# A change to a kernel

A Trainium2 kernel in raw Bass. Each change is traced through the code before it is run; then its result is given, and at the end why.

## The inputs

From the reference program:

~~~python
kernel_name = 'mk_metaformer_d1_conv_nchw512_r4_ecfa96'
~~~

The reference program's inputs, by name, type and shape:

~~~text
x: float32 [4, 128, 16, 16]
L0_conv_norm_g: float32 [128]
L0_conv_norm_b: float32 [128]
L0_conv_in_proj_w: float32 [128, 32]
L0_conv_conv_w: float32 [64, 4]
L0_conv_conv_b: float32 [64]
L0_conv_x_proj_w: float32 [34, 64]
L0_conv_dt_proj_w: float32 [64, 2]
L0_conv_dt_proj_b: float32 [64]
L0_conv_A_log: float32 [64, 16]
L0_conv_D_param: float32 [64]
L0_conv_out_proj_w: float32 [32, 64]
L0_conv_proj_w: float32 [128, 128]
L0_conv_proj_b: float32 [128]
L0_conv_skip_scale: float32 [1]
L0_ffn_router_w: float32 [16, 128]
L0_ffn_gate_w: float32 [16, 128, 256]
L0_ffn_up_w: float32 [16, 128, 256]
L0_ffn_down_w: float32 [16, 256, 128]
~~~

## The kernel

This version passes the check below. Parts that the changes do not touch are left out, as marked.

~~~python
from contextlib import ExitStack
import numpy as np
import concourse.bass as bass
from concourse import mybir
P = 128
BATCH, C, T = 4, 128, 256
CHUNKS, DM, DI = 4, 32, 64
PAIRS = CHUNKS // 2
NS = 16
RANK = 2
TAPS = 4
E, F = 16, 256
FH = F // P
N = PAIRS * T
BLK = T // P
LN2 = float(np.log(2.0))
EPS_IN, EPS = 1e-6, 1e-5
LOG1P_SCALE = 0.28174741
QUAD1 = (1.267423225, 1.1272176987)
QUAD2 = (-0.77120759, 2.0020381392)
ROOT = float(np.sqrt(LOG1P_SCALE))
STEPS = BATCH * NS
FIRST = 28
ITEMS = BATCH * E
BESIDE = STEPS - FIRST
LAG = 2
BY_PE = 2 * NS
BC_RING = 6
G_RING = 4
U_RING = HC_RING = 4
H_RING = 3
LAST_C2 = FIRST - 2
BESIDE_STEPS = {"DVE": {1: "gated", 4: "norm", 6: "tokens", 7: "top", 8: "mix"},
                "PE": {1: "out", 2: "var", 4: "centre", 5: "var_t", 7: "logits", 8: "turn", 9: "x1"},
                "ACT": {1: "sq", 2: "rstd", 4: "sq_t", 5: "rstd_t", 7: "exp", 8: "gates", 9: "x1", 10: "spread"}}
BESIDE_ITEMS = {"DVE": {0: "gated", 3: "norm", 6: "tokens", 7: "top", 8: "mix"},
                "PE": {0: "total", 1: "out", 2: "var", 4: "centre", 5: "var_t", 7: "logits", 9: "turn", 10: "x1",
                       11: "skip_D"},
                "ACT": {1: "sq", 2: "rstd", 4: "sq_t", 5: "rstd_t", 8: "exp", 9: "gates", 10: "x1"}}
BESIDE_TAIL = {"DVE": {0: "gated", 2: "norm", 4: "tokens", 5: "top", 6: "mix"},
               "PE": {0: "total", 1: "out", 2: "var", 3: "centre", 4: "var_t", 5: "logits", 7: "turn", 8: "x1"},
               "ACT": {1: "sq", 2: "rstd", 3: "sq_t", 4: "rstd_t", 6: "exp", 7: "gates", 8: "x1", 9: "spread"}}
F32, F32R, U32 = mybir.dt.float32, mybir.dt.float32r, mybir.dt.uint32
ALU, ACT = mybir.AluOpType, mybir.ActivationFunctionType
COLS = {}
_at = 0
for _name, _width in (("norm_g", 1), ("norm_b", 1), ("proj_b", 1), ("skip", 1), ("conv_w", TAPS), ("conv_b", 1),
                      ("D", 1), ("dt_b", 1), ("A_log", NS), ("in_x", P), ("in_z", P), ("bc", P), ("dt_in", P),
# ... lines 49 to 51 left out
NPACK = _at
def build(nc, x, params, gate_w, up_w, down_w, out):
    with ExitStack() as ctx:
        def sb(name, shape, dt=F32):
            return ctx.enter_context(nc.sbuf_tensor(name, shape, dt))
        bank = [ctx.enter_context(nc.psum_tensor(f"bank{i}", [P, N], F32)) for i in range(8)]
        R, H = 4, 7
        STATE_SUM = (5, 6, 6, 6)
        def da_bank(k):
            return k % 2 if k < FIRST else 0
        def c_bank(k):
            return (2, 3)[k % 2] if k < LAST_C2 else 3
        def gate_bank(n):
            return (2, 1)[n % 2]
        def up_bank(n):
            return 5 if n < BESIDE else (5, 0)[n % 2]
        def sum_bank(b):
            return 3 if b < BATCH - 1 else 7
        def before(bank_of, k):
            return max((j + 1 for j in range(k) if bank_of(j) == bank_of(k)), default=0)
        X = sb("X", [P, BATCH, T])
# ... lines 73 to 78 left out
        ident = sb("ident", [P, P])
        M = sb("M", [P, P])
        wprep = sb("wprep", [P, 3, P])
        skip_w = sb("skip_w", [P, P])
        proj_w = sb("proj_w", [P, P])
        centred_w = sb("centred_w", [P, P])
        D_w = sb("D_w", [P, P])
        bias = sb("bias", [P, 1])
        bias_c = sb("bias_c", [P, 1])
        shift = sb("shift", [P, 1])
        iota_e = sb("iota_e", [P, BLK, E])
        A = sb("A", [P, NS])
        unit = sb("unit", [P, 2 * NS])
        xm = sb("xm", [P, BATCH, T])
        sq = sb("sq", [P, BATCH, T])
        chk = sb("chk", [P, BATCH, T])
        xc = sb("xc", [P, BATCH, N])
# ... lines 96 to 98 left out
        L = sb("L", [P, BLK, E])
        top = sb("top", [P, BLK, 8])
# ... lines 101 to 105 left out
        CE = sb("CE", [E, BATCH, T])
        Gs = sb("Gs", [P, G_RING, N])
        xs = sb("xs", [P, 2, N])
# ... lines 109 to 111 left out
        hc = sb("hc", [P, HC_RING, N])
# ... lines 113 to 116 left out
        with ExitStack() as rows_ctx:
            BC_rows = rows_ctx.enter_context(nc.sbuf_tensor("BC_rows", [4 * NS, BATCH, N], F32))
        C_rows = sb("C_rows", [P, BATCH, N], F32R)
        BC_far = nc.dram_tensor("BC_far", (BATCH, 4 * NS, N), F32, kind="Internal").ap()
        CE_far = nc.dram_tensor("CE_far", (BATCH, E // 2, N), F32, kind="Internal").ap()
        var_in_w = xc[:, 0, 0:P]
        part = sq[:, 0:2, :].rearrange("p b t -> p (b t)")
        tn = xm
# ... lines 125 to 128 left out
        def half(buf, i):
            return buf[:, 2 * i:2 * i + 2, :].rearrange("p b t -> p (b t)")
        eps_in, eps, zero, rest_row, quad1, quad2 = (cst[:, i:i + 1] for i in range(6))
        def p(name):
            a, b = COLS[name]
            return par[:, a:b]
        names = ("x_in0 x_in1 par_in wg_in wu_in wd_in mean_c const0 const1 ident0 ident_r M_r D_w_r rest0 unit0 unit1 sel_r "
                 "A_r prep_r prepd_r skipw_r projw_r bias_r bias_p bias_c_r da0 shift_r "
                 "cen_r sq_r var_r ln_r rstd_r norm_r chk_r xi_r z_r tap0_r conv_r xc_r zs_r dtraw_r bc_r brow_r brow_a bch_r bcl_r pC "
                 "abs_r relu_r lz_r lw_r s1_r s2_r t1_r t2_r dt_r dtx_r "
                 "dA_r u_r scan_r hc_r red_r acc_r tot_r y_r "
                 "op_r bsq_r bvar_r bln_r brstd_r y3_r x1p_r x1_r tc_r tsq_r tvar_r tln_r trstd_r tn_r "
                 "lg_r L_r top_r topi_r topf_r ex_r sum_r w0_r w1_r eq_r ow_r ce_r tr_r ceh_r "
                 "xs_r g_r up_r th_r m_r hid_r yd_r res_r out_d "
                 ).split() \
            + [f"far{b}" for b in range(BATCH)] + [f"BC_in{i}" for i in range(BC_RING)] \
            + [f"ce_far{b}" for b in range(BATCH)] + [f"Gs_in{i}" for i in range(G_RING)]
        S = {n: ctx.enter_context(nc.semaphore(n)) for n in names}
        def by_pe(k):
            return k < BY_PE or k % NS == NS - 1
        def red_count(k):
            return sum(1 for i in range(k) if by_pe(i))
        def acc_count(k):
            return sum(1 for i in range(BY_PE, k) if not by_pe(i) and i % NS)
        def step_at(slot):
            return FIRST + slot
        def soft_turn(k):
            g, o = divmod(k - 1, 5)
            return (g + 1, o) if 0 <= g and g + 1 < BATCH else (None, None)
        def chain(engine, k):
            b, o = divmod(k, NS)
            if b - 1 not in range(BATCH):
                return None, None
            table = (BESIDE_STEPS if b == 1 else BESIDE_TAIL if b == BATCH else BESIDE_ITEMS)[engine]
            return table.get(o), b - 1
        block = ctx.enter_context(nc.Block())
        @block.sync
        def _(sp):
            for i in range(2):
                sp.dma_start(X[:, 2 * i:2 * i + 2, :], x[2 * i:2 * i + 2].rearrange("b c t -> c b t"))\
                    .then_inc(S[f"x_in{i}"], 16)
            sp.dma_start(Wg[:], gate_w.rearrange("e h f -> h e f")).then_inc(S["wg_in"], 16)
            sp.dma_start(Wu[:], up_w.rearrange("e h f -> h e f")).then_inc(S["wu_in"], 16)
            sp.dma_start(Wd[:], down_w.rearrange("e (f p) h -> p e f h", p=P)).then_inc(S["wd_in"], 16)
            def spread_bc(k):
                b, s = divmod(k, NS)
                if s == 0:
                    sp.wait_ge(S[f"far{b}"], 16)
                old = k - BC_RING
                if old >= 0:
                    sp.wait_ge(S["u_r" if old < FIRST else "hc_r"], old + 1)
                width = N if k < FIRST else 2 * N
                row = BC_far[b].rearrange("(j s w) n -> j s (w n)", w=2, j=2)[:, s:s + 1]
                for j in range(2):
                    sp.dma_start(BCs[DI * j:DI * (j + 1), k % BC_RING].rearrange("p w n -> p (w n)")[:, 0:width],
                                 row[j, :, 0:width].broadcast_to([DI, width])).then_inc(S[f"BC_in{k % BC_RING}"], 16)
            def put_rows(b):
                if b < 2:
                    sp.wait_ge(S["brow_r"], b + 1)
                else:
                    sp.wait_ge(S["brow_a"], BATCH - b)
                sp.dma_start(BC_far[b], BC_rows[:, b, :]).then_inc(S[f"far{b}"], 16)
            def put_result(b):
                sp.wait_ge(S["res_r"], b + 1)
                sp.dma_start(out[b], X[:, b, :]).then_inc(S["out_d"], 16)
            put_rows(0)
            for k in range(BC_RING):
                spread_bc(k)
            put_rows(1)
            for k in range(BC_RING, STEPS):
                spread_bc(k)
                if k in (NS // 2, NS // 2 + 1):
                    put_rows(k - NS // 2 + 2)
                if k - FIRST == E + 7:
                    put_result(0)
            for b in range(1, BATCH):
                put_result(b)
            sp.wait_ge(S["out_d"], 16 * BATCH)
        @block.gpsimd
        def _(pool):
# ... lines 209 to 215 left out
            pool.wait_ge(S["mean_c"], 1)
            g.tensor_tensor(M[:], ident[:], mean_w[:], ALU.subtract).then_inc(S["M_r"], 1)
            g.memset(var_in_w, (1.0 + EPS) / C).then_inc(S["const0"], 1)
            for i, value in enumerate((EPS_IN * EPS, EPS, 0.0, 0.0, ROOT * QUAD1[0], QUAD2[0])):
                g.memset(cst[:, i:i + 1], value).then_inc(S["const0"], 1)
            for row in (32, 96):
                pool.wait_ge(S["const0"], 7)
                if row > 32:
                    pool.wait_ge(S["rest0"], 1)
                g.memset(cst[row:row + 32, 3:4], -1.0).then_inc(S["rest0"], 1)
            pool.wait_ge(S["rest0"], 2)
            g.memset(unit[:], 0.0).then_inc(S["unit0"], 1)
            pool.wait_ge(S["unit0"], 1)
            for q in range(4):
                v = unit[32 * q:32 * q + 32, :]
                g.affine_select(out=v, in_=v, compare_op=ALU.not_equal, fill=1.0, base=0,
                                pattern=[[-1, 32]], channel_multiplier=1).then_inc(S["unit1"], 1)
            pool.wait_ge(S["unit1"], 4)
            g.iota(iota_e[:], pattern=[[0, BLK], [1, E]], base=0, channel_multiplier=0,
                   allow_small_or_imprecise_dtypes=True).then_inc(S["const1"], 1)
            pool.wait_ge(S["par_in"], 16)
            g.tensor_scalar(D_w[:], ident[:], p("D"), None, ALU.mult).then_inc(S["D_w_r"], 1)
            def scan_source(b):
                pool.wait_ge(S["dt_r"], b + 1)
                g.tensor_tensor(dtx[:, b, :], dt[:, b, :], xc[:, b, :], ALU.mult).then_inc(S["dtx_r"], 1)
            def add_relu(b):
                pool.wait_ge(S["t2_r"], b + 1)
                g.tensor_tensor(dt[:, b, :], dt[:, b, :], y[:, b, :], ALU.add).then_inc(S["dt_r"], 1)
            def scan_input(k):
                if k % NS == 0:
                    pool.wait_ge(S["dtx_r"], k // NS + 1)
                pool.wait_ge(S[f"BC_in{k % BC_RING}"], 32 * (k // BC_RING + 1))
                if k >= U_RING:
                    pool.wait_ge(S["scan_r"], k - U_RING + 1)
                g.tensor_tensor(u[:, k % U_RING], dtx[:, k // NS, :], BCs[:, k % BC_RING, 0], ALU.mult)\
                    .then_inc(S["u_r"], 1)
            def add_state(k):
                if BY_PE <= k < STEPS and not by_pe(k) and k % NS:
                    pool.wait_ge(S["hc_r"], k + 1)
                    pool.wait_ge(S["acc_r"], acc_count(k))
                    g.tensor_tensor(y[:, k // NS, :], y[:, k // NS, :], hc[:, k % HC_RING], ALU.add).then_inc(S["acc_r"], 1)
            def scale_tokens(pr):
                b = 2 * pr // E
                pool.wait_ge(S[f"Gs_in{pr % G_RING}"], 16 * (pr // G_RING + 1))
                if pr >= 2:
                    pool.wait_ge(S["up_r"], 2 * (pr - 1))
                g.tensor_tensor(xs[:, pr % 2, :].rearrange("p (e t) -> p e t", t=T),
                                tn[:, b:b + 1, :].broadcast_to([P, 2, T]),
                                Gs[:, pr % G_RING, :].rearrange("p (e t) -> p e t", t=T), ALU.mult).then_inc(S["xs_r"], 1)
            scan_source(0)
            scan_input(0)
            scan_input(1)
            for k in range(FIRST):
                scan_input(k + 2)
                gr, o = soft_turn(k - 2)
                if o == 3:
                    add_relu(gr)
                if o == 4:
                    scan_source(gr)
            scale_tokens(0)
            for n in range(ITEMS):
                k = step_at(n)
                if k + 2 < STEPS:
                    scan_input(k + 2)
                add_state(k - 1)
                if n % 2 == 0 and n + 2 < ITEMS and (n + 2) % E:
# ... lines 282 to 285 left out
        def _(act):
            a = nc.scalar
            act.dma_start(par[:], params).then_inc(S["par_in"], 16)
            a.preload_act_table_set("natural_log_exp_and_others")
            act.wait_ge(S["par_in"], 16)
            act.wait_ge(S["const0"], 7)
            a.activation(A[:], p("A_log"), ACT.Exp, bias=zero).then_inc(S["A_r"], 1)
            for i in range(2):
# ... lines 294 to 301 left out
            def gate_z(b):
                act.wait_ge(S["z_r"], 4 * (b // 2) + 3 + b % 2)
                a.activation(zs[:, b, :], bank[b][:], ACT.Silu, bias=zero).then_inc(S["zs_r"], 1)
            def present_tap(b):
                act.wait_ge(S["xi_r"], 4 * (b // 2) + 3 + b % 2)
                cw = COLS["conv_w"][0] + TAPS - 1
                a.activation(y[:, b, :], bank[4 + b][:], ACT.Copy, scale=par[:, cw:cw + 1]).then_inc(S["tap0_r"], 1)
            def convolved(b):
                i, j = divmod(b, 2)
                act.wait_ge(S["conv_r"], (TAPS - 1) * 2 * i + (TAPS - 2) * 2 + j + 1)
                a.activation(xc[:, b, :], y[:, b, :], ACT.Silu, bias=p("conv_b")).then_inc(S["xc_r"], 1)
            def round_c(b):
                act.wait_ge(S["bc_r"], b + 1)
                a.activation(C_rows[64:128, b, :], bank[b][64:128, :], ACT.Copy).then_inc(S["bch_r"], 1)
            def bc_rows(b):
                act.wait_ge(S["bc_r"], b + 1)
                a.activation(BC_rows[:, b, :], bank[b][0:4 * NS, :], ACT.Copy).then_inc(S["brow_a"], 1)
            def softplus_z(b):
                act.wait_ge(S["abs_r"], b + 1)
                act.wait_ge(S["shift_r"], 1)
                a.activation(dt[:, b, :], dt[:, b, :], ACT.Sigmoid, scale=-1.0, bias=shift[:]).then_inc(S["lz_r"], 1)
            def square_z(b):
                act.wait_ge(S["lz_r"], b + 1)
                a.activation(dtx[:, b, :], dt[:, b, :], ACT.Square, bias=zero).then_inc(S["lw_r"], 1)
# ... lines 326 to 331 left out
            def quadratic_2(b):
                if b == 0:
                    act.wait_ge(S["abs_r"], 2)
                else:
                    act.wait_ge(S["t1_r"], b + 1)
                a.activation(bank[R + 1 if b == 0 else R][:], dtx[:, b, :], ACT.Square, bias=quad2)\
                    .then_inc(S["s2_r"], 1)
# ... lines 339 to 359 left out
            def decay(k):
                if k % NS == 0:
                    act.wait_ge(S["dt_r"], k // NS + 1)
                if before(da_bank, k):
                    act.wait_ge(S["scan_r"], before(da_bank, k))
                s = k % NS
                rows = [v.rearrange("p (q t) -> p q t", t=T)[:, :, 1:T] for v in (bank[da_bank(k)][:], dt[:, k // NS, :])]
                a.activation(rows[0], rows[1], ACT.Exp, scale=A[:, s:s + 1], bias=zero).then_inc(S["dA_r"], 1)
            a.preload_act_table_set("natural_log_exp_and_others")
            act.wait_ge(S["A_r"], 2)
            act.wait_ge(S["da0"], 2)
            for k in range(2):
                decay(k)
                bc_rows(BATCH - 1 - k)
            def spread_gate(pr):
                b, i = divmod(pr, E // 2)
                if i == 0:
                    act.wait_ge(S[f"ce_far{b}"], 16)
                if pr >= G_RING:
                    act.wait_ge(S["xs_r"], pr - G_RING + 1)
                act.dma_start(Gs[:, pr % G_RING, :], CE_far[b, i:i + 1, :].broadcast_to([P, N]))\
                    .then_inc(S[f"Gs_in{pr % G_RING}"], 16)
            def back(item, b, tables):
                if item == "sq":
                    act.wait_ge(S["op_r"], b + 1)
                    a.activation(sq[:, b, :], bank[R][:, 0:T], ACT.Square, bias=zero).then_inc(S["bsq_r"], 1)
                if item == "sq_t":
                    act.wait_ge(S["tc_r"], b + 1)
                    if b == 0:
                        act.wait_ge(S["bias_c_r"], 1)
                    a.activation(sq[:, b, :], bank[R][:, 0:T], ACT.Square, bias=bias_c[:]).then_inc(S["tsq_r"], 1)
                if item in ("rstd", "rstd_t"):
                    if tables:
                        a.preload_act_table_set("natural_log_exp_and_others")
                    v_r, l_r, r_r = ("bvar_r", "bln_r", "brstd_r") if item == "rstd" else ("tvar_r", "tln_r", "trstd_r")
                    act.wait_ge(S[v_r], b + 1)
                    a.activation(sq[:, b, :], bank[R][:, T:2 * T], ACT.Ln, bias=eps).then_inc(S[l_r], 1)
                    act.wait_ge(S[l_r], b + 1)
                    a.activation(sq[:, b, :], sq[:, b, :], ACT.Exp, scale=-0.5, bias=zero).then_inc(S[r_r], 1)
                    if tables:
                        a.preload_act_table_set("exp_and_others")
                if item == "exp":
                    for i in range(BLK):
                        act.wait_ge(S["top_r"], BLK * b + i + 1)
                        a.activation(e1[:, i, :], top[:, i, 0:1], ACT.Exp, scale=-1.0, bias=top[:, i, 1:2])\
                            .then_inc(S["ex_r"], 1)
                    act.wait_ge(S["ex_r"], BLK * (b + 1))
                    a.activation(e_sum[:], e1[:], ACT.Copy, bias=1.0).then_inc(S["sum_r"], 1)
                if item == "gates":
                    act.wait_ge(S["tr_r"], BLK * (b + 1))
                    a.activation(CE[:, b, :], bank[R][0:E, 0:T], ACT.Copy, scale=0.5).then_inc(S["ceh_r"], 1)
                    act.wait_ge(S["ceh_r"], b + 1)
                    act.dma_start(CE_far[b].rearrange("g (e t) -> (g e) t", t=T), CE[:, b, :])\
                        .then_inc(S[f"ce_far{b}"], 16)
                if item == "x1":
                    act.wait_ge(S["x1p_r"], b + 1)
                    act.wait_ge(S["bias_r"], 1)
                    a.activation(X[:, b, :], bank[R][:, T:2 * T], ACT.Identity, bias=bias[:]).then_inc(S["x1_r"], 1)
                if item == "spread":
                    spread_gate(b * E // 2)
                    spread_gate(b * E // 2 + 1)
                    if b == 0:
                        spread_gate(2)
            def gate_tanh(n):
                act.wait_ge(S["g_r"], n + 1)
                if n >= 2:
                    act.wait_ge(S["hid_r"], n - 1)
                a.activation(th[:, n % 2], bank[gate_bank(n)][:], ACT.Tanh, scale=0.5, bias=zero).then_inc(S["th_r"], 1)
            for k in range(FIRST):
# ... lines 429 to 432 left out
                    square_z(gr)
                if o == 1:
                    quadratic_1(gr)
                if o == 2:
                    quadratic_2(gr)
                back(*chain("ACT", k), False)
            a.preload_act_table_set("exp_and_others")
            gate_tanh(0)
            for n in range(ITEMS):
                k = step_at(n)
                if n + 1 < ITEMS:
                    gate_tanh(n + 1)
                if k + 1 < STEPS:
                    decay(k + 1)
                back(*chain("ACT", k), True)
                if n % E == E - 2 and n // E < BATCH - 2:
                    spread_gate(n // 2 + 1)
                    spread_gate(n // 2 + 2)
                pr = n // 2 + 3
                if n % 2 == 0 and pr < ITEMS // 2 and pr % (E // 2) > 1:
                    spread_gate(pr)
        @block.vector
        def _(dve):
            v = nc.vector
            dve.wait_ge(S["unit1"], 4)
            v.tensor_copy(sel[:].rearrange("r s (j d) -> r s j d", j=2),
                          unit[:].rearrange("r (j s o) -> r s j o", j=2, o=1).broadcast_to([P, NS, 2, DI]))\
                .then_inc(S["sel_r"], 1)
            dve.wait_ge(S["A_r"], 1)
            v.tensor_scalar(A[:], A[:], -1.0, None, ALU.mult).then_inc(S["A_r"], 1)
            dve.wait_ge(S["par_in"], 16)
            dve.wait_ge(S["M_r"], 1)
            v.tensor_scalar(shift[:], p("dt_b"), -LN2, None, ALU.add).then_inc(S["shift_r"], 1)
            v.tensor_scalar(skip_w[:], M[:], p("skip"), None, ALU.mult).then_inc(S["skipw_r"], 1)
# ... lines 467 to 491 left out
            def magnitude(b):
                dve.wait_ge(S["relu_r"], b + 1)
                v.scalar_tensor_tensor(dt[:, b, :], y[:, b, :], 2.0, bank[4 + b][:], ALU.mult, ALU.subtract)\
                    .then_inc(S["abs_r"], 1)
            def positive(b):
                dve.wait_ge(S["dtraw_r"], b + 1)
                v.tensor_scalar(y[:, b, :], bank[4 + b][:], p("dt_b"), 0.0, ALU.add, ALU.max).then_inc(S["relu_r"], 1)
            def bc_rows(b):
                dve.wait_ge(S["bc_r"], b + 1)
                v.tensor_copy(BC_rows[:, b, :], bank[b][0:4 * NS, :]).then_inc(S["brow_r"], 1)
            def c_rest(b):
                dve.wait_ge(S["bch_r"], b + 1)
                v.scalar_tensor_tensor(C_rows[64:128, b, :], C_rows[64:128, b, :].bitcast(F32), rest_row[64:128],
                                       bank[b][64:128, :], ALU.mult, ALU.add).then_inc(S["bcl_r"], 1)
            def factor_1(b):
                dve.wait_ge(S["s1_r"], b + 1)
                v.scalar_tensor_tensor(part, bank[R][:], LOG1P_SCALE * QUAD1[1], dt[:, b, :], ALU.add, ALU.mult)\
                    .then_inc(S["t1_r"], 1)
            def factor_2(b):
                dve.wait_ge(S["s2_r"], b + 1)
                dve.wait_ge(S["t1_r"], b + 1)
                v.scalar_tensor_tensor(dt[:, b, :], bank[R + 1 if b == 0 else R][:], QUAD2[1], part, ALU.add, ALU.mult)\
                    .then_inc(S["t2_r"], 1)
# ... lines 515 to 523 left out
            v.tensor_tensor(dt[:, 0, :], dt[:, 0, :], y[:, 0, :], ALU.add).then_inc(S["dt_r"], 1)
# ... lines 525 to 531 left out
            def scan(k):
                dve.wait_ge(S["dA_r"], k + 1)
                dve.wait_ge(S["u_r"], k + 1)
                if k > FIRST:
                    dve.wait_ge(S["hc_r"], k)
                elif k >= H_RING:
                    dve.wait_ge(S["hc_r"], k - H_RING + 1)
                dst = h[:, k % H_RING] if k < FIRST else bank[H][:]
                v.tensor_tensor_scan(dst, bank[da_bank(k)][:], u[:, k % U_RING], 0.0, ALU.mult, ALU.add)\
                    .then_inc(S["scan_r"], 1)
            def weigh(k):
                dve.wait_ge(S["scan_r"], k + 1)
                old = k - HC_RING
                if old >= 0 and by_pe(old):
                    dve.wait_ge(S["red_r"], red_count(old + 1))
                elif old >= 0 and old % NS:
                    dve.wait_ge(S["acc_r"], acc_count(old + 1))
                dst = y[:, k // NS, :] if k >= BY_PE and k % NS == 0 else hc[:, k % HC_RING]
                if k < FIRST:
                    dve.wait_ge(S["pC"], k + 1)
                    v.tensor_tensor(dst, h[:, k % H_RING], bank[c_bank(k)][:], ALU.mult).then_inc(S["hc_r"], 1)
                else:
                    v.tensor_tensor(dst, BCs[:, k % BC_RING, 1], bank[H][:], ALU.mult).then_inc(S["hc_r"], 1)
            def back(item, b):
                if item == "gated":
                    if b < BY_PE // NS:
                        dve.wait_ge(S["red_r"], NS * (b + 1))
                    else:
                        dve.wait_ge(S["tot_r"], b - BY_PE // NS + 1)
                    v.tensor_tensor(y[:, b, :], zs[:, b, :], bank[STATE_SUM[b]][:], ALU.mult).then_inc(S["y_r"], 1)
                if item == "norm":
                    dve.wait_ge(S["brstd_r"], b + 1)
                    v.tensor_tensor(chk[:, b, :], bank[R][:, 0:T], sq[:, b, :], ALU.mult).then_inc(S["y3_r"], 1)
                if item == "tokens":
                    dve.wait_ge(S["trstd_r"], b + 1)
                    v.scalar_tensor_tensor(tn[:, b, :], bank[R][:, 0:T], bias_c[:], sq[:, b, :], ALU.add, ALU.mult)\
                        .then_inc(S["tn_r"], 1)
                if item == "top":
                    dve.wait_ge(S["lg_r"], b + 1)
                    v.tensor_copy(L[:].rearrange("p i e -> p (i e)"), bank[R][:, 0:BLK * E]).then_inc(S["L_r"], 1)
                    dve.wait_ge(S["L_r"], b + 1)
                    for i in range(BLK):
                        v.max(top[:, i, :], L[:, i, :]).then_inc(S["top_r"], 1)
                    for i in range(BLK):
                        dve.wait_ge(S["top_r"], BLK * b + i + 1)
                        v.max_index(topi[:, i, :], top[:, i, :], L[:, i, :]).then_inc(S["topi_r"], 1)
                    dve.wait_ge(S["topi_r"], BLK * (b + 1))
                    v.tensor_copy(topf, topi[:, :, 0:2]).then_inc(S["topf_r"], 1)
                    dve.wait_ge(S["topf_r"], b + 1)
                    for j in range(2):
                        v.tensor_tensor(oh[:, j], iota_e[:], topf[:, :, j:j + 1].broadcast_to([P, BLK, E]),
                                        ALU.is_equal).then_inc(S["eq_r"], 1)
                if item == "mix":
                    dve.wait_ge(S["sum_r"], b + 1)
                    v.reciprocal(w01[:, :, 0:1], e_sum[:]).then_inc(S["w0_r"], 1)
                    dve.wait_ge(S["w0_r"], b + 1)
                    v.tensor_tensor(w01[:, :, 1:2], e1[:], w01[:, :, 0:1], ALU.mult).then_inc(S["w1_r"], 1)
                    dve.wait_ge(S["eq_r"], 2 * (b + 1))
                    v.tensor_tensor(oh[:, 0], oh[:, 0], w01[:, :, 0:1].broadcast_to([P, BLK, E]), ALU.mult)\
                        .then_inc(S["ow_r"], 1)
                    dve.wait_ge(S["w1_r"], b + 1)
                    v.tensor_tensor(second, oh[:, 1], w01[:, :, 1:2].broadcast_to([P, BLK, E]), ALU.mult)\
                        .then_inc(S["ow_r"], 1)
                    dve.wait_ge(S["ow_r"], 2 * (b + 1))
                    v.tensor_tensor(combine[:], oh[:, 0], second, ALU.add).then_inc(S["ce_r"], 1)
            def gate(n):
                dve.wait_ge(S["th_r"], n + 1)
                v.scalar_tensor_tensor(th[:, n % 2], th[:, n % 2], 1.0, bank[gate_bank(n)][:], ALU.add, ALU.mult)\
                    .then_inc(S["m_r"], 1)
            def hidden(n):
                dve.wait_ge(S["up_r"], n + 1)
                dve.wait_ge(S["m_r"], n + 1)
                if n >= 4:
                    dve.wait_ge(S["yd_r"], n - 3)
                v.tensor_tensor(hid[:, n % 4], th[:, n % 2], bank[up_bank(n)][:], ALU.mult).then_inc(S["hid_r"], 1)
            def result(b):
                dve.wait_ge(S["yd_r"], (b + 1) * E)
                dve.wait_ge(S["x1_r"], b + 1)
                v.tensor_tensor(X[:, b, :], X[:, b, :], bank[sum_bank(b)][:, 0:T], ALU.add).then_inc(S["res_r"], 1)
            for k in range(FIRST):
                scan(k)
                gr, o = soft_turn(k)
                if o == 2:
                    factor_1(gr)
                if o == 3:
                    factor_2(gr)
                back(*chain("DVE", k))
                if k:
                    weigh(k - 1)
            weigh(FIRST - 1)
            for n in range(ITEMS):
                k = step_at(n)
                gate(n)
                if k < STEPS:
                    scan(k)
                hidden(n)
                if k < STEPS:
                    weigh(k)
                if n % E == 1 and n >= E:
                    result(n // E - 1)
                back(*chain("DVE", k))
            result(BATCH - 1)
        @block.tensor
        def _(pe):
            t = nc.tensor
            def mm(o, w, r, name, start=True, stop=True):
                return t.matmul(o, w, r, start=start, stop=stop).then_inc(S[name], 1)
            def keep_warm(count, b):
                for _ in range(count):
                    t.matmul(bank[b][:, 0:P], mean_w[:], mean_w[:], start=True, stop=True)
            pe.wait_ge(S["mean_c"], 1)
            keep_warm(11, 6)
            pe.wait_ge(S["M_r"], 1)
            for i in range(2):
                pe.wait_ge(S[f"x_in{i}"], 16)
                mm(bank[i][:], M[:], half(X, i), "cen_r")
            pe.wait_ge(S["const0"], 7)
            for i in range(2):
                pe.wait_ge(S["sq_r"], i + 1)
# ... lines 651 to 678 left out
            for i in range(2):
# ... lines 680 to 682 left out
                for b in (2 * i, 2 * i + 1):
                    pe.wait_ge(S["zs_r"], b + 1)
                    mm(bank[b][:], p("bc"), xc[:, b, :], "bc_r")
            def skip_D(b):
                if b == 0:
                    pe.wait_ge(S["D_w_r"], 1)
                    pe.wait_ge(S["t2_r"], 1)
                elif b == 1:
                    pe.wait_ge(S["abs_r"], BATCH)
                else:
                    pe.wait_ge(S["y_r"], b)
                t.matmul(bank[STATE_SUM[b]][:], D_w[:], xc[:, b, :], start=True, stop=False)
            def sum_state(k):
                b, s = divmod(k, NS)
                if s == 0:
                    skip_D(b)
                pe.wait_ge(S["hc_r"], k + 1)
                mm(bank[STATE_SUM[b]][:], ident[:], hc[:, k % HC_RING], "red_r", False, k < BY_PE and s == NS - 1)
            def spread_c(k):
                if before(c_bank, k):
                    pe.wait_ge(S["hc_r"], before(c_bank, k))
                else:
                    pe.wait_ge(S["brow_a"], 2 - k)
                mm(bank[c_bank(k)][:], sel[64:128, k % NS, :], C_rows[64:128, k // NS, :], "pC")
            pe.wait_ge(S["sel_r"], 1)
            pe.wait_ge(S["abs_r"], BATCH)
            keep_warm(16, 7)
            pe.wait_ge(S["bcl_r"], 2)
            spread_c(0)
            def back(item, b):
                r, r2 = bank[R][:, 0:T], bank[R][:, T:2 * T]
                if item == "skip_D" and b + 1 < BATCH:
                    skip_D(b + 1)
                if item == "total" and b >= BY_PE // NS:
                    sum_state(NS * (b + 1) - 1)
                    pe.wait_ge(S["acc_r"], acc_count(NS * (b + 1)))
                    mm(bank[STATE_SUM[b]][:], ident[:], y[:, b, :], "tot_r", False, True)
                if item == "out":
                    if b == 0:
                        pe.wait_ge(S["t2_r"], BATCH)
                        pe.wait_ge(S["skipw_r"], 1)
                    pe.wait_ge(S["y_r"], b + 1)
                    t.matmul(r, wprep[:, 0, :], y[:, b, 0:T], start=True, stop=False)
                    t.matmul(r, wprep[:, 1, :], y[:, b, T:2 * T], start=False, stop=False)
                    mm(r, skip_w[:], chk[:, b, :], "op_r", False, True)
                if item == "var":
                    pe.wait_ge(S["bsq_r"], b + 1)
                    mm(r2, mean_w[:], sq[:, b, :], "bvar_r")
                if item == "centre":
                    pe.wait_ge(S["y3_r"], b + 1)
                    t.matmul(r, centred_w[:], chk[:, b, :], start=True, stop=False)
                    mm(r, M[:], X[:, b, :], "tc_r", False, True)
                if item == "var_t":
                    pe.wait_ge(S["tsq_r"], b + 1)
                    mm(r2, mean_w[:], sq[:, b, :], "tvar_r")
                if item == "logits":
                    pe.wait_ge(S["tn_r"], b + 1)
                    for j in range(BLK):
                        o_ = t.matmul(bank[R][:, j * E:(j + 1) * E], tn[:, b, j * P:(j + 1) * P], p("router"),
                                      start=True, stop=True)
                    o_.then_inc(S["lg_r"], 1)
                if item == "turn":
                    pe.wait_ge(S["ce_r"], b + 1)
                    for j in range(BLK):
                        t.transpose(bank[R][0:E, j * P:(j + 1) * P], combine[:, j, :], ident[:]).then_inc(S["tr_r"], 1)
                if item == "x1":
                    pe.wait_ge(S["ceh_r"], b + 1)
                    t.matmul(r2, proj_w[:], chk[:, b, :], start=True, stop=False)
                    mm(r2, ident[:], X[:, b, :], "x1p_r", False, True)
            def gate(n):
                b, e = divmod(n, E)
                if n == 0:
                    pe.wait_ge(S["wg_in"], 16)
                if e == 0:
                    pe.wait_ge(S["tn_r"], b + 1)
                j = before(gate_bank, n)
                if j:
                    pe.wait_ge(S["m_r"], j)
                elif n == 0:
                    pe.wait_ge(S["hc_r"], LAST_C2 - 1)
                else:
                    pe.wait_ge(S["scan_r"], FIRST)
                for f in range(FH):
                    o = t.matmul(bank[gate_bank(n)][:, f * T:(f + 1) * T], Wg[:, e, f * P:(f + 1) * P], tn[:, b, :],
                                 start=True, stop=True)
                o.then_inc(S["g_r"], 1)
            def up(n):
                b, e = divmod(n, E)
                pr, j = divmod(n, 2)
                ts = slice(j * T, (j + 1) * T)
                pe.wait_ge(S["xs_r"], pr + 1)
                i = before(up_bank, n)
                if i:
                    pe.wait_ge(S["hid_r"], i)
                elif n == 0:
                    pe.wait_ge(S["y_r"], 1)
                    pe.wait_ge(S["wu_in"], 16)
                else:
                    pe.wait_ge(S["scan_r"], STEPS)
                for f in range(FH):
                    o = t.matmul(bank[up_bank(n)][:, f * T:(f + 1) * T], Wu[:, e, f * P:(f + 1) * P],
                                 xs[:, pr % 2, ts], start=True, stop=True)
                o.then_inc(S["up_r"], 1)
            def down(n):
                b, e = divmod(n, E)
                pe.wait_ge(S["hid_r"], n + 1)
                if n == 0:
                    pe.wait_ge(S["wd_in"], 16)
                    pe.wait_ge(S["hc_r"], FIRST)
                elif e == 0 and b < BATCH - 1:
                    pe.wait_ge(S["res_r"], b)
                elif e == 0:
                    pe.wait_ge(S["hc_r"], STEPS)
                for f in range(FH):
                    o = t.matmul(bank[sum_bank(b)][:, 0:T], Wd[:, e, f, :], hid[:, n % 4, f * T:(f + 1) * T],
                                 start=e == 0 and f == 0, stop=e == E - 1 and f == FH - 1)
                o.then_inc(S["yd_r"], 1)
            for k in range(FIRST):
                if k == FIRST - 1:
                    gate(0)
                back(*chain("PE", k))
                if k + 1 < FIRST:
                    spread_c(k + 1)
                if k:
                    sum_state(k - 1)
                if k < FIRST - 4:
                    keep_warm(1, 7)
            for n in range(ITEMS):
                k = step_at(n)
                if n + 1 < ITEMS:
                    gate(n + 1)
                up(n)
                back(*chain("PE", k))
                if n >= LAG:
                    down(n - LAG)
                if k - 1 < BY_PE:
                    sum_state(k - 1)
            for n in range(ITEMS - LAG, ITEMS):
                down(n)
def kernel(**inputs):
    import concourse.bacc as bacc
    from concourse.bass_utils import run_bass_kernel_spmd as run
    a = {k.removeprefix("L0_"): np.asarray(v) for k, v in inputs.items()}
    par = np.zeros((P, NPACK), np.float32)
    def put(name, m, row=0, col=0):
        c0 = COLS[name][0] + col
        par[row:row + m.shape[0], c0:c0 + m.shape[1]] = m
# ... lines 830 to 857 left out
    args = [nc.dram_tensor(k, v.shape, F32, kind="ExternalInput").ap() for k, v in arrays.items()]
    out = nc.dram_tensor("out", (BATCH, C, T), F32, kind="ExternalOutput").ap()
# ... lines 860 to 863 left out
~~~

## The check

Each version is built for the chip and then run in the instruction-level simulator with its race detector on. The run must end, and the outputs must be finite and agree with the reference within bounds. A version can fail by a data race, a semaphore race, a deadlock, NaN or inf, wrong values, a read of memory that it has not written, or a refusal by the build. The simulator fills memory that was never written with NaN and refuses most reads of bytes that still belong to an earlier tile.

## Change 1, to the kernel above

~~~diff
--- before.py
+++ after.py
@@ -20,26 +20,22 @@
 QUAD2 = (-0.77120759, 2.0020381392)
 ROOT = float(np.sqrt(LOG1P_SCALE))
 STEPS = BATCH * NS
-FIRST = 28
+FIRST = 27
 ITEMS = BATCH * E
 BESIDE = STEPS - FIRST
 LAG = 2
-BY_PE = 2 * NS
 BC_RING = 6
 G_RING = 4
 U_RING = HC_RING = 4
 H_RING = 3
 LAST_C2 = FIRST - 2
-BESIDE_STEPS = {"DVE": {1: "gated", 4: "norm", 6: "tokens", 7: "top", 8: "mix"},
-                "PE": {1: "out", 2: "var", 4: "centre", 5: "var_t", 7: "logits", 8: "turn", 9: "x1"},
-                "ACT": {1: "sq", 2: "rstd", 4: "sq_t", 5: "rstd_t", 7: "exp", 8: "gates", 9: "x1", 10: "spread"}}
-BESIDE_ITEMS = {"DVE": {0: "gated", 3: "norm", 6: "tokens", 7: "top", 8: "mix"},
-                "PE": {0: "total", 1: "out", 2: "var", 4: "centre", 5: "var_t", 7: "logits", 9: "turn", 10: "x1",
-                       11: "skip_D"},
-                "ACT": {1: "sq", 2: "rstd", 4: "sq_t", 5: "rstd_t", 8: "exp", 9: "gates", 10: "x1"}}
-BESIDE_TAIL = {"DVE": {0: "gated", 2: "norm", 4: "tokens", 5: "top", 6: "mix"},
-               "PE": {0: "total", 1: "out", 2: "var", 3: "centre", 4: "var_t", 5: "logits", 7: "turn", 8: "x1"},
-               "ACT": {1: "sq", 2: "rstd", 3: "sq_t", 4: "rstd_t", 6: "exp", 7: "gates", 8: "x1", 9: "spread"}}
+BESIDE_STEPS = {"DVE": {1.5: "gated", 4: "norm", 6: "tokens", 6.5: "top", 7: "mix", 8.5: "xs"},
+                "PE": {1: "out", 1.5: "var", 3.5: "centre", 4: "var_t", 5.5: "logits", 6.5: "turn", 7: "gates", 14: "x1"},
+                "ACT": {1: "sq", 2: "rstd", 3: "sq_t", 4: "rstd_t", 5: "exp", 6: "gates", 10: "spread", 14: "x1"}}
+BESIDE_ITEMS = {"DVE": {0.5: "gated", 2: "norm", 5: "tokens", 6: "top", 7: "mix"},
+                "PE": {0.25: "total", 0.5: "out", 1.5: "var", 3: "centre", 3.5: "var_t", 6: "logits", 8: "turn",
+                       12: "x1", 13: "skip_D"},
+                "ACT": {1.25: "sq", 1: "rstd", 3.25: "sq_t", 4: "rstd_t", 7.25: "exp", 8.25: "gates", 12: "x1"}}
 F32, F32R, U32 = mybir.dt.float32, mybir.dt.float32r, mybir.dt.uint32
 ALU, ACT = mybir.AluOpType, mybir.ActivationFunctionType
 COLS = {}
@@ -86,6 +82,7 @@
         bias = sb("bias", [P, 1])
         bias_c = sb("bias_c", [P, 1])
         shift = sb("shift", [P, 1])
+        one_row = sb("one_row", [E, 2, P])
         iota_e = sb("iota_e", [P, BLK, E])
         A = sb("A", [P, NS])
         unit = sb("unit", [P, 2 * NS])
@@ -132,7 +129,7 @@
         def p(name):
             a, b = COLS[name]
             return par[:, a:b]
-        names = ("x_in0 x_in1 par_in wg_in wu_in wd_in mean_c const0 const1 ident0 ident_r M_r D_w_r rest0 unit0 unit1 sel_r "
+        names = ("x_in0 x_in1 par_in wg_in wu_in wd_in mean_c const0 const1 ident0 ident_r M_r D_w_r rest0 unit0 unit1 sel_r row0 one_row_r G0_r "
                  "A_r prep_r prepd_r skipw_r projw_r bias_r bias_p bias_c_r da0 shift_r "
                  "cen_r sq_r var_r ln_r rstd_r norm_r chk_r xi_r z_r tap0_r conv_r xc_r zs_r dtraw_r bc_r brow_r brow_a bch_r bcl_r pC "
                  "abs_r relu_r lz_r lw_r s1_r s2_r t1_r t2_r dt_r dtx_r "
@@ -145,22 +142,26 @@
             + [f"ce_far{b}" for b in range(BATCH)] + [f"Gs_in{i}" for i in range(G_RING)]
         S = {n: ctx.enter_context(nc.semaphore(n)) for n in names}
         def by_pe(k):
-            return k < BY_PE or k % NS == NS - 1
+            return k <= NS or k % NS == NS - 1 or (k < FIRST and k % 2 == 0)
+        def opens_y(k):
+            return not by_pe(k) and not any(not by_pe(j) for j in range(k - k % NS, k))
         def red_count(k):
             return sum(1 for i in range(k) if by_pe(i))
         def acc_count(k):
-            return sum(1 for i in range(BY_PE, k) if not by_pe(i) and i % NS)
+            return sum(1 for i in range(k) if not by_pe(i) and not opens_y(i))
+        def gates_in(pr):
+            return 16 * sum(1 for i in range(1, pr + 1) if i % G_RING == pr % G_RING)
         def step_at(slot):
             return FIRST + slot
         def soft_turn(k):
             g, o = divmod(k - 1, 5)
             return (g + 1, o) if 0 <= g and g + 1 < BATCH else (None, None)
-        def chain(engine, k):
+        def chain(engine, k, late=0):
             b, o = divmod(k, NS)
             if b - 1 not in range(BATCH):
                 return None, None
-            table = (BESIDE_STEPS if b == 1 else BESIDE_TAIL if b == BATCH else BESIDE_ITEMS)[engine]
-            return table.get(o), b - 1
+            table = (BESIDE_STEPS if b == 1 else BESIDE_ITEMS)[engine]
+            return table.get(o + late), b - 1
         block = ctx.enter_context(nc.Block())
         @block.sync
         def _(sp):
@@ -231,6 +232,10 @@
                 g.affine_select(out=v, in_=v, compare_op=ALU.not_equal, fill=1.0, base=0,
                                 pattern=[[-1, 32]], channel_multiplier=1).then_inc(S["unit1"], 1)
             pool.wait_ge(S["unit1"], 4)
+            g.memset(one_row[:], 0.0).then_inc(S["row0"], 1)
+            pool.wait_ge(S["row0"], 1)
+            g.affine_select(out=one_row[:], in_=one_row[:], compare_op=ALU.not_equal, fill=1.0, base=0,
+                            pattern=[[-1, 2], [0, P]], channel_multiplier=1).then_inc(S["one_row_r"], 1)
             g.iota(iota_e[:], pattern=[[0, BLK], [1, E]], base=0, channel_multiplier=0,
                    allow_small_or_imprecise_dtypes=True).then_inc(S["const1"], 1)
             pool.wait_ge(S["par_in"], 16)
@@ -250,15 +255,17 @@
                 g.tensor_tensor(u[:, k % U_RING], dtx[:, k // NS, :], BCs[:, k % BC_RING, 0], ALU.mult)\
                     .then_inc(S["u_r"], 1)
             def add_state(k):
-                if BY_PE <= k < STEPS and not by_pe(k) and k % NS:
+                if 0 <= k < STEPS and not by_pe(k) and not opens_y(k):
                     pool.wait_ge(S["hc_r"], k + 1)
                     pool.wait_ge(S["acc_r"], acc_count(k))
                     g.tensor_tensor(y[:, k // NS, :], y[:, k // NS, :], hc[:, k % HC_RING], ALU.add).then_inc(S["acc_r"], 1)
             def scale_tokens(pr):
                 b = 2 * pr // E
-                pool.wait_ge(S[f"Gs_in{pr % G_RING}"], 16 * (pr // G_RING + 1))
+                pool.wait_ge(S[f"Gs_in{pr % G_RING}"], gates_in(pr))
                 if pr >= 2:
                     pool.wait_ge(S["up_r"], 2 * (pr - 1))
+                else:
+                    pool.wait_ge(S["xs_r"], 1)
                 g.tensor_tensor(xs[:, pr % 2, :].rearrange("p (e t) -> p e t", t=T),
                                 tn[:, b:b + 1, :].broadcast_to([P, 2, T]),
                                 Gs[:, pr % G_RING, :].rearrange("p (e t) -> p e t", t=T), ALU.mult).then_inc(S["xs_r"], 1)
@@ -272,7 +279,7 @@
                     add_relu(gr)
                 if o == 4:
                     scan_source(gr)
-            scale_tokens(0)
+                add_state(k - 1)
             for n in range(ITEMS):
                 k = step_at(n)
                 if k + 2 < STEPS:
@@ -373,7 +380,7 @@
                 bc_rows(BATCH - 1 - k)
             def spread_gate(pr):
                 b, i = divmod(pr, E // 2)
-                if i == 0:
+                if i == 0 or pr == 1:
                     act.wait_ge(S[f"ce_far{b}"], 16)
                 if pr >= G_RING:
                     act.wait_ge(S["xs_r"], pr - G_RING + 1)
@@ -396,7 +403,7 @@
                     a.activation(sq[:, b, :], bank[R][:, T:2 * T], ACT.Ln, bias=eps).then_inc(S[l_r], 1)
                     act.wait_ge(S[l_r], b + 1)
                     a.activation(sq[:, b, :], sq[:, b, :], ACT.Exp, scale=-0.5, bias=zero).then_inc(S[r_r], 1)
-                    if tables:
+                    if tables or item == "rstd_t":
                         a.preload_act_table_set("exp_and_others")
                 if item == "exp":
                     for i in range(BLK):
@@ -416,10 +423,8 @@
                     act.wait_ge(S["bias_r"], 1)
                     a.activation(X[:, b, :], bank[R][:, T:2 * T], ACT.Identity, bias=bias[:]).then_inc(S["x1_r"], 1)
                 if item == "spread":
-                    spread_gate(b * E // 2)
-                    spread_gate(b * E // 2 + 1)
-                    if b == 0:
-                        spread_gate(2)
+                    spread_gate(1)
+                    spread_gate(2)
             def gate_tanh(n):
                 act.wait_ge(S["g_r"], n + 1)
                 if n >= 2:
@@ -436,16 +441,16 @@
                 if o == 2:
                     quadratic_2(gr)
                 back(*chain("ACT", k), False)
-            a.preload_act_table_set("exp_and_others")
             gate_tanh(0)
             for n in range(ITEMS):
                 k = step_at(n)
                 if n + 1 < ITEMS:
                     gate_tanh(n + 1)
+                back(*chain("ACT", k, 0.25), True)
                 if k + 1 < STEPS:
                     decay(k + 1)
                 back(*chain("ACT", k), True)
-                if n % E == E - 2 and n // E < BATCH - 2:
+                if n % E == E - 2 and n + 2 < ITEMS:
                     spread_gate(n // 2 + 1)
                     spread_gate(n // 2 + 2)
                 pr = n // 2 + 3
@@ -544,9 +549,11 @@
                 old = k - HC_RING
                 if old >= 0 and by_pe(old):
                     dve.wait_ge(S["red_r"], red_count(old + 1))
-                elif old >= 0 and old % NS:
+                elif old >= 0 and not opens_y(old):
                     dve.wait_ge(S["acc_r"], acc_count(old + 1))
-                dst = y[:, k // NS, :] if k >= BY_PE and k % NS == 0 else hc[:, k % HC_RING]
+                if opens_y(k):
+                    dve.wait_ge(S["dt_r"], k // NS + 1)
+                dst = y[:, k // NS, :] if opens_y(k) else hc[:, k % HC_RING]
                 if k < FIRST:
                     dve.wait_ge(S["pC"], k + 1)
                     v.tensor_tensor(dst, h[:, k % H_RING], bank[c_bank(k)][:], ALU.mult).then_inc(S["hc_r"], 1)
@@ -554,10 +561,10 @@
                     v.tensor_tensor(dst, BCs[:, k % BC_RING, 1], bank[H][:], ALU.mult).then_inc(S["hc_r"], 1)
             def back(item, b):
                 if item == "gated":
-                    if b < BY_PE // NS:
-                        dve.wait_ge(S["red_r"], NS * (b + 1))
+                    if b == 0:
+                        dve.wait_ge(S["red_r"], NS)
                     else:
-                        dve.wait_ge(S["tot_r"], b - BY_PE // NS + 1)
+                        dve.wait_ge(S["tot_r"], b)
                     v.tensor_tensor(y[:, b, :], zs[:, b, :], bank[STATE_SUM[b]][:], ALU.mult).then_inc(S["y_r"], 1)
                 if item == "norm":
                     dve.wait_ge(S["brstd_r"], b + 1)
@@ -594,6 +601,11 @@
                         .then_inc(S["ow_r"], 1)
                     dve.wait_ge(S["ow_r"], 2 * (b + 1))
                     v.tensor_tensor(combine[:], oh[:, 0], second, ALU.add).then_inc(S["ce_r"], 1)
+                if item == "xs":
+                    dve.wait_ge(S["G0_r"], 1)
+                    v.tensor_tensor(xs[:, 0, :].rearrange("p (e t) -> p e t", t=T), tn[:, 0:1, :].broadcast_to([P, 2, T]),
+                                    bank[up_bank(0)][:].rearrange("p (e t) -> p e t", t=T), ALU.mult)\
+                        .then_inc(S["xs_r"], 1)
             def gate(n):
                 dve.wait_ge(S["th_r"], n + 1)
                 v.scalar_tensor_tensor(th[:, n % 2], th[:, n % 2], 1.0, bank[gate_bank(n)][:], ALU.add, ALU.mult)\
@@ -609,26 +621,29 @@
                 dve.wait_ge(S["x1_r"], b + 1)
                 v.tensor_tensor(X[:, b, :], X[:, b, :], bank[sum_bank(b)][:, 0:T], ALU.add).then_inc(S["res_r"], 1)
             for k in range(FIRST):
+                back(*chain("DVE", k))
                 scan(k)
                 gr, o = soft_turn(k)
                 if o == 2:
                     factor_1(gr)
                 if o == 3:
                     factor_2(gr)
-                back(*chain("DVE", k))
+                back(*chain("DVE", k, 0.5))
                 if k:
                     weigh(k - 1)
-            weigh(FIRST - 1)
             for n in range(ITEMS):
                 k = step_at(n)
                 gate(n)
+                if n % E == 2 and n >= E:
+                    result(n // E - 1)
                 if k < STEPS:
                     scan(k)
+                if n == 0:
+                    weigh(FIRST - 1)
+                back(*chain("DVE", k, 0.5))
                 hidden(n)
                 if k < STEPS:
                     weigh(k)
-                if n % E == 1 and n >= E:
-                    result(n // E - 1)
                 back(*chain("DVE", k))
             result(BATCH - 1)
         @block.tensor
@@ -697,7 +712,7 @@
                 if s == 0:
                     skip_D(b)
                 pe.wait_ge(S["hc_r"], k + 1)
-                mm(bank[STATE_SUM[b]][:], ident[:], hc[:, k % HC_RING], "red_r", False, k < BY_PE and s == NS - 1)
+                mm(bank[STATE_SUM[b]][:], ident[:], hc[:, k % HC_RING], "red_r", False, k == NS - 1)
             def spread_c(k):
                 if before(c_bank, k):
                     pe.wait_ge(S["hc_r"], before(c_bank, k))
@@ -713,7 +728,7 @@
                 r, r2 = bank[R][:, 0:T], bank[R][:, T:2 * T]
                 if item == "skip_D" and b + 1 < BATCH:
                     skip_D(b + 1)
-                if item == "total" and b >= BY_PE // NS:
+                if item == "total":
                     sum_state(NS * (b + 1) - 1)
                     pe.wait_ge(S["acc_r"], acc_count(NS * (b + 1)))
                     mm(bank[STATE_SUM[b]][:], ident[:], y[:, b, :], "tot_r", False, True)
@@ -745,6 +760,13 @@
                     pe.wait_ge(S["ce_r"], b + 1)
                     for j in range(BLK):
                         t.transpose(bank[R][0:E, j * P:(j + 1) * P], combine[:, j, :], ident[:]).then_inc(S["tr_r"], 1)
+                if item == "gates":
+                    pe.wait_ge(S["one_row_r"], 1)
+                    pe.wait_ge(S["ceh_r"], 1)
+                    for e in range(2):
+                        o_ = t.matmul(bank[up_bank(0)][:, e * T:(e + 1) * T], one_row[:, e, :], CE[:, 0, :],
+                                      start=True, stop=True)
+                    o_.then_inc(S["G0_r"], 1)
                 if item == "x1":
                     pe.wait_ge(S["ceh_r"], b + 1)
                     t.matmul(r2, proj_w[:], chk[:, b, :], start=True, stop=False)
@@ -759,7 +781,7 @@
                 if j:
                     pe.wait_ge(S["m_r"], j)
                 elif n == 0:
-                    pe.wait_ge(S["hc_r"], LAST_C2 - 1)
+                    pe.wait_ge(S["hc_r"], LAST_C2)
                 else:
                     pe.wait_ge(S["scan_r"], FIRST)
                 for f in range(FH):
@@ -798,24 +820,29 @@
                                  start=e == 0 and f == 0, stop=e == E - 1 and f == FH - 1)
                 o.then_inc(S["yd_r"], 1)
             for k in range(FIRST):
-                if k == FIRST - 1:
+                back(*chain("PE", k))
+                if k == FIRST - 2:
                     gate(0)
-                back(*chain("PE", k))
+                if k == NS:
+                    sum_state(k - 1)
                 if k + 1 < FIRST:
                     spread_c(k + 1)
-                if k:
+                back(*chain("PE", k, 0.5))
+                if 0 < k != NS and by_pe(k - 1):
                     sum_state(k - 1)
-                if k < FIRST - 4:
+                if k < NS - 1:
                     keep_warm(1, 7)
             for n in range(ITEMS):
                 k = step_at(n)
+                back(*chain("PE", k, 0.25))
                 if n + 1 < ITEMS:
                     gate(n + 1)
                 up(n)
                 back(*chain("PE", k))
                 if n >= LAG:
                     down(n - LAG)
-                if k - 1 < BY_PE:
+                back(*chain("PE", k, 0.5))
+                if k - 1 < STEPS and by_pe(k - 1) and k % NS:
                     sum_state(k - 1)
             for n in range(ITEMS - LAG, ITEMS):
                 down(n)
~~~

### Trace

1. Diff order, facts only.
   - Constants: FIRST 27, so LAST_C2 = 25 and BESIDE = 37. BY_PE goes, the tables get fractional keys, and BESIDE_TAIL goes.
   - New SBUF `one_row` [16,2,128]; new semaphores row0, one_row_r, G0_r.
   - `by_pe`, `opens_y`, `acc_count` and `gates_in` are new or rewritten; `chain` gains `late`.
   - Pool: builds `one_row`, changes `add_state`, drops `scale_tokens(0)`.
   - ACT: table preload after rstd_t, spread only for pairs 1 and 2, a 0.25 slot.
   - DVE: `weigh` targets, "gated" waits, new "xs", moved `back`, `result` and `weigh(FIRST - 1)`.
   - PE: "gates" into bank 5, gate(0) at trip 25, `sum_state` moved.

2. Step split. `by_pe` holds for 0..16, 18, 20, 22, 24, 26, 31, 47, 63. `opens_y` holds for 17, 32, 48. In batch 1 the adds are 19, 21, 23, 25, 27, 28, 29, 30, so acc_count(32) = 8. Pool calls add_state(k-1) for every k in both loops, so each add is issued once, in that order.

3. Does each PE step get one `sum_state`, in order? Trips 1..15 issue 0..14. Trip 16 issues 15 early, and `k != NS` stops a repeat. Trip 17 issues 16 with skip_D(1); then 18, 20, 22, 24. Item n=0 (k=27) issues 26. At k=32, `k % NS` skips 31 because "total" issues it, and likewise 47 and 63. red_count(27) = 22 and red_count(32) = 23 agree with issue order, and PE matmuls complete in program order.

4. hc ring reuse. weigh(20) waits red_r 17 (step 16). weigh(23) waits acc_r 1 (step 19). weigh(21) has old=17, which lives in y; slot 1's earlier user, 13, was covered when weigh(17) waited red_r 14. weigh(36) skips old=32, but weigh(32) waited acc_count(29). weigh(35) waits red_r 23, issued at PE n=5 while DVE is at n=8. Every reuse is guarded.

5. Is y[:,1] free when weigh(17) overwrites it? `add_relu` reads y, then increments dt_r; `opens_y` adds `dve.wait_ge(S["dt_r"], k // NS + 1)`, here 2. add_state(19) waits hc_r 20, later adds wait acc_r, and "total" waits acc_r 8 before reading y. gated(1) waits tot_r 1 before overwriting it. Ordered.

6. Odd FIRST and banks 0/1. da_bank(27) = 0 and step 26 also used bank 0, so decay(27) waits scan_r 27. ACT's FIRST-loop decay line is left out; the item loop begins with decay(28), so the hidden lines must reach 27, as they reached 28 before. scan(26) needs nothing ACT does after that decay: DVE trip 26 has no chain item. Bank 1 was last read by scan(25), and gate(1) waits scan_r 27.

7. Bank 2/3. c_bank(24) is 2; 25 and 26 are 3. gate(0) waits hc_r 25, exactly weigh(24). At PE trip 25 this precedes spread_c(26), but weigh(24) needs only pC 25 from trip 23, so no cycle. down(0) waits hc_r 27, and weigh(26) now runs at n=0 after scan(27). scan(27) waits only hc_r 25 and writes bank 7, while weigh(26) reads `h`. scan(28) waits hc_r 28.

8. Batch 0 chain, hunting a cycle.
   - PE trip 16 issues sum_state(15); DVE trip 17 gated waits red_r 16; PE trip 17 "out" waits y_r 1.
   - "var" sits after spread_c(18), which needs weigh(16), issued after gated with pC 17 already produced.
   - PE "centre" at trip 19 late waits y3_r from DVE trip 20's start; DVE needs nothing later on PE than spread_c(19) to get there.
   - PE "logits" at trip 21 late waits tokens at DVE trip 22's start.
   - "top" at DVE trip 22 late follows scan(22). ACT "exp" at trip 21 blocks on top, so decay(22) must precede it; the item is last in ACT's visible trip, after the hidden lines.
   - "mix" at DVE trip 23 gets sum_r; PE turn at trip 22 late gets ce_r; ACT gates at trip 22, PE gates at trip 23, DVE xs at trip 24. It proceeds.

9. New gate path. `one_row` has 1 where channel equals the first pattern index, so K=16 stationary rows select CE[e] and broadcast it to 128 partitions. PE waits one_row_r and ceh_r. Each output is 256 fp32 columns in one bank; the second `start` clears only bits, harmless with no accumulation, as the Trainium skill's PSUM page says. Bank 5's state sum was read by gated, and PE had waited y_r 1 in "out". CE carries the 0.5 factor as the DMA path did, so values match.

10. "xs" reads tn, written by the same engine, with no tn_r wait. Stale? The Vector page warns same-engine read-after-write needs a semaphore. PE logits waited tn_r 1, and G0_r follows through top, mix, turn and CE, so `dve.wait_ge(S["G0_r"], 1)` carries it. It has one PSUM input, which is legal. up(0) overwrites bank 5 only after xs_r 1.

11. xs_r has two incrementers. Pool pair 1 waits xs_r 1, so DVE's increment is first. Gs slot 0 first holds pair 4, and gates_in(4) = 16; pair 1 gives 16 and pair 5 gives 32. spread_gate(1) has the added ce_far0 wait.

12. Later batches. k=32: PE total precedes gate(6), then gated, then "out" late. k=33: ACT runs sq, decay, rstd; PE var is after down(4), which needs only hid_r 5. sq_t at 35 follows centre on PE; exp at 39 follows top at 38; gates at 40 (n=13) precede the n=14 spread. Last batch: total at n=37, CE at n=45, spread_gate(24) at n=46. up(37) takes bank 0 after scan_r 64.

13. Bank 4: ACT x1 for batch 0 (n=3) against PE "out" for batch 1 (k=32)? gated(1) comes after DVE gate(5), which waits th_r 6, issued on ACT after x1; ACT is FIFO. Closed.

14. result(0) at n=18 waits yd_r 16, down(15) at PE n=17. down(16) waits res_r 1 at PE n=18, and DVE gate(18) needs only PE n=17. No cycle; result(2) at n=50 has x1_r 3 from n=33.

15. ACT tables: the preload at trip 20 follows the last soft turn (trip 15), and later work is Exp, Copy and Tanh. `one_row` costs 1 KiB per partition; the SBUF total cannot be formed from the printed lines.

16. No fault found. The riskiest access is DVE "xs" reading bank 5 and tn, closed by the G0_r wait and by up(0)'s xs_r wait. Residual doubt lies in the hidden ACT decay and Pool scheduling lines. The forecast is a pass.

Verdict before the run: it passes the check (chance of passing: 82 in 100).

### Result

The version passed the check.

## Why change 1 passed

A near version failed with a data race:

~~~text
RaceCondition: Single-core race (core 0)
READ(CE_far) without proper synchronization with prior op WRITE(CE_far) that updates ce_far0 to 16, but this READ only waited on ce_far0 >= 0. Both are SDMA packets (numbered per (queue, engine) ring, over the whole run, in the order their producers registered them): prior is packets on HWDGE queue of Activation (qActDynamicHW) engines 0,1,2,3,4,5,6,7,8,9,10,11,12,13,14,15 (#1 on engine 0); current is packets on HWDGE queue of Activation (qActDynamicHW) engines 0,1,2,3,4,5,6,7,8,9,10,11,12,13,14,15 (#2 on engine 0): the two DMAs spray these bytes over their engines differently (or the simulato [cut]
[cut]
~~~

From that version to this one:

~~~diff
--- before.py
+++ after.py
@@ -381,5 +381,5 @@
             def spread_gate(pr):
                 b, i = divmod(pr, E // 2)
-                if i == 0:
+                if i == 0 or pr == 1:
                     act.wait_ge(S[f"ce_far{b}"], 16)
                 if pr >= G_RING:
~~~

The version holds although CE_far's first reader changed. In the unchanged kernel "spread" called `spread_gate(b * E // 2)`; for b = 0 that is pair 0, whose `i == 0` made ACT wait `ce_far0` before any read. Now pair 0 comes through the PE into bank 5, and "spread" calls only `spread_gate(1)` and `spread_gate(2)`, with i = 1 and 2. Nothing else on ACT waits for the write of `CE_far[0]`.

`if i == 0 or pr == 1:` restores the wait. Pair 1 is the first read, and pairs 2 to 7 are issued later on ACT, behind it. Batches 1 to 3 start at pairs 8, 16 and 24, where i = 0 still fires.

The near version lacked `or pr == 1`. Its message names a READ of CE_far that "only waited on ce_far0 >= 0" after a WRITE that updates `ce_far0` to 16, both on the Activation queue; the reader is likely `spread_gate(1)`. The deciding rule is on the DMA skill page: a DMA's read of what an earlier DMA writes is not ordered after that write by sharing an engine or queue, and only the completion semaphore orders them. The message faults such a pair on one queue, and adds that the two DMAs spray these bytes over their engines differently. ACT's wait on `ceh_r` covers only the compute write of CE, not its copy to DRAM.

On a chip. No chip run of this version is shown, and a pass in the simulator leaves that open.

The trace in hindsight. The forecast was right. The deciding place is in step 11: "spread_gate(1) has the added ce_far0 wait". The step did not say why it is needed: with pair 0 gone, no `i == 0` call occurs for batch 0, and queue order does not replace the wait. Step 16 named "xs" as the riskiest access instead; its G0_r chain does hold.

Step 15 is false in "later work is Exp, Copy and Tanh": "x1" for batch 0 also runs Identity at n = 3, and "sq" for batch 1 runs Square at n = 6, before that item's "rstd" preload.

Step 6 and, in step 8, decay(22) rested on left-out ACT lines. The pass settles those doubts for the simulator.

To carry over. When a change stops issuing the first DMA of a group that carried the group's only wait, check that the new first reader waits on the writer's completion semaphore; issue on the same queue does not order them.
